# Rescheduling of the five engine streams: startup loads, RoPE of the next group, attention-times-V pieces, and the gate, expert and FFN steps of the previous group

A Trainium2 kernel in raw Bass, reviewed for correctness before it was run.

## The reference

~~~python
import numpy as np
import jax
import jax.numpy as jnp
def _softmax(x, axis=-1):
    return jax.nn.softmax(x, axis=axis)
def _gelu(x):
    return jax.nn.gelu(x, approximate=True)
def _silu(x):
    return jax.nn.silu(x)
def _sigmoid(x):
    return jax.nn.sigmoid(x)
def _layernorm(x, axis=-1, eps=1e-05):
    m = jnp.mean(x, axis=axis, keepdims=True)
    v = jnp.var(x, axis=axis, keepdims=True)
    return (x - m) / jnp.sqrt(v + eps)
def _scatter_add(tgt, idx, src, axis=0):
    return tgt.at[idx].add(src)
def _segment_sum(src, seg, n):
    return jax.ops.segment_sum(src, seg, n)
kernel_name = 'mk_adaln_attn_ffn_d1_seqx_r8_5a3939'
def setup_inputs(seed: int=0):
    np.random.seed(seed)
    _w = jnp.asarray
    def _rec_inputs():
        import jax
        import jax.numpy as jnp
        _rk = jax.random.key(seed)
        x = -7.109e-05 + 0.9999 * jax.random.normal(jax.random.fold_in(_rk, 1), (32, 32, 512), jnp.float32)
        _lenS = 32 - jax.random.randint(jax.random.fold_in(_rk, 7), (32,), 0, max(1, 32 // 4) + 1, jnp.int32)
        _lenS2 = 32 - jax.random.randint(jax.random.fold_in(_rk, 8), (32,), 0, max(1, 32 // 4) + 1, jnp.int32)
        itok_B_0_30 = jax.random.randint(jax.random.fold_in(_rk, 11), (32,), 0, 31, jnp.int32)
        itok_B_0_7 = jax.random.randint(jax.random.fold_in(_rk, 12), (32,), 0, 8, jnp.int32)
        return (x, itok_B_0_30, itok_B_0_7)
    x, itok_B_0_30, itok_B_0_7 = _rec_inputs()
    def _L0_cond_setup():
        import jax, jax.numpy as jnp
        import numpy as np
        B, C, D, T, S = (64, 32, 32, 512, 32)
        key = jax.random.key(seed)
        k1, k2, k3 = jax.random.split(key, 3)
        x = jax.random.normal(k1, (B, C, T), dtype=jnp.float32)
        subjects = jax.random.randint(k2, (B,), 0, S, dtype=jnp.int64)
        weights = jax.random.normal(k3, (S, C, D), dtype=jnp.float32) * (1.0 / np.sqrt(C))
        return {'x': x, 'subjects': subjects, 'weights': weights}
    _L0_cond_all = _L0_cond_setup()
    _L0_cond_in = {k: v for k, v in _L0_cond_all.items() if k in ('weights',)}
    del _L0_cond_all
    def _L0_attn_setup():
        import math
        import jax, jax.numpy as jnp
        import numpy as np
        def _rope_tables(T, h, dtype):
            pos = jnp.arange(T, dtype=jnp.float32)
            thetas = 1.0 / 10000.0 ** (jnp.arange(0, h, 2, dtype=jnp.float32) / h)
            pt = jnp.outer(pos, thetas)
            pt = jnp.concatenate([pt, pt], axis=-1)
            return (jnp.sin(pt).astype(dtype), jnp.cos(pt).astype(dtype))
        def _apply_rope(x, sin, cos):
            h = x.shape[-1]
            rot = jnp.concatenate([-x[..., h // 2:], x[..., :h // 2]], axis=-1)
            return x * cos + rot * sin
        key = jax.random.key(seed)
        ks = jax.random.split(key, 5)
        B, T, C = (2, 256, 512)
        s = 1.0 / math.sqrt(C)
        return {'x': jax.random.normal(ks[0], (B, T, C), dtype=jnp.float32), 'wq': jax.random.normal(ks[1], (C, C), dtype=jnp.float32) * s, 'wk': jax.random.normal(ks[2], (C, C), dtype=jnp.float32) * s, 'wv': jax.random.normal(ks[3], (C, C), dtype=jnp.float32) * s, 'wo': jax.random.normal(ks[4], (C, C), dtype=jnp.float32) * s}
    _L0_attn_all = _L0_attn_setup()
    _L0_attn_in = {k: v for k, v in _L0_attn_all.items() if k in ('wq', 'wk', 'wv', 'wo')}
    del _L0_attn_all
    def _L0_cond2_setup():
        import jax, jax.numpy as jnp
        import numpy as np
        TOP_K = 2
        LANG_BIAS = 5.0
        SCALING = 32.0 / 16.0
        LANGUAGE_PAD_ID = -1
        key = jax.random.key(seed)
        ks = jax.random.split(key, 6)
        B, T, D, O, E, R = (4, 256, 512, 512, 8, 16)
        x = jax.random.normal(ks[0], (B, T, D), dtype=jnp.float32)
        language_ids = jax.random.randint(ks[1], (B,), 0, E).astype(jnp.int64)
        W = jax.random.normal(ks[2], (O, D), dtype=jnp.float32) * (1.0 / np.sqrt(D))
        Wr = jax.random.normal(ks[3], (E, D), dtype=jnp.float32) * (1.0 / np.sqrt(D))
        A = jax.random.normal(ks[4], (E, R, D), dtype=jnp.float32) * (1.0 / np.sqrt(D))
        Bm = jax.random.normal(ks[5], (O, R), dtype=jnp.float32) * 0.0
        Bm = jnp.broadcast_to(Bm, (E, O, R)) + jax.random.normal(ks[5], (E, O, R), dtype=jnp.float32) * 0.02
        return {'x': x, 'language_ids': language_ids, 'W': W, 'Wr': Wr, 'A': A, 'B': Bm}
    _L0_cond2_all = _L0_cond2_setup()
    _L0_cond2_in = {k: v for k, v in _L0_cond2_all.items() if k in ('W', 'Wr', 'A', 'B')}
    del _L0_cond2_all
    def _L0_ffn_setup():
        import jax, jax.numpy as jnp
        import numpy as np
        B, L, H, Dh, M = (4, 256, 16, 32, 128)
        D = H * Dh
        key = jax.random.key(seed)
        kx, ku, kd, kp = jax.random.split(key, 4)
        x = jax.random.normal(kx, (B, L, D), dtype=jnp.float32)
        up = jax.random.normal(ku, (H, Dh, M), dtype=jnp.float32)
        down = jax.random.normal(kd, (H, M, Dh), dtype=jnp.float32)
        perm = jax.random.permutation(kp, D)
        return {'x': x, 'up': up, 'down': down, 'perm': perm}
    _L0_ffn_all = _L0_ffn_setup()
    _L0_ffn_in = {k: v for k, v in _L0_ffn_all.items() if k in ('up', 'down', 'perm')}
    del _L0_ffn_all
    return {'x': x, 'itok_B_0_30': itok_B_0_30, 'itok_B_0_7': itok_B_0_7, 'L0_cond_weights': _L0_cond_in['weights'], 'L0_attn_wq': _L0_attn_in['wq'], 'L0_attn_wk': _L0_attn_in['wk'], 'L0_attn_wv': _L0_attn_in['wv'], 'L0_attn_wo': _L0_attn_in['wo'], 'L0_cond2_W': _L0_cond2_in['W'], 'L0_cond2_Wr': _L0_cond2_in['Wr'], 'L0_cond2_A': _L0_cond2_in['A'], 'L0_cond2_B': _L0_cond2_in['B'], 'L0_ffn_up': _L0_ffn_in['up'], 'L0_ffn_down': _L0_ffn_in['down'], 'L0_ffn_perm': _L0_ffn_in['perm']}
def reference(x, itok_B_0_30, itok_B_0_7, L0_cond_weights, L0_attn_wq, L0_attn_wk, L0_attn_wv, L0_attn_wo, L0_cond2_W, L0_cond2_Wr, L0_cond2_A, L0_cond2_B, L0_ffn_up, L0_ffn_down, L0_ffn_perm):
    import jax
    import jax.numpy as jnp
    def _L0_cond_ref(x, subjects, weights):
        import jax, jax.numpy as jnp
        import numpy as np
        B, C, D, T, S = (64, 32, 32, 512, 32)
        w = weights[subjects]
        return jnp.einsum('bct,bcd->bdt', x, w)
    def _L0_attn_ref(x, wq, wk, wv, wo):
        import math
        import jax, jax.numpy as jnp
        import numpy as np
        def _rope_tables(T, h, dtype):
            pos = jnp.arange(T, dtype=jnp.float32)
            thetas = 1.0 / 10000.0 ** (jnp.arange(0, h, 2, dtype=jnp.float32) / h)
            pt = jnp.outer(pos, thetas)
            pt = jnp.concatenate([pt, pt], axis=-1)
            return (jnp.sin(pt).astype(dtype), jnp.cos(pt).astype(dtype))
        def _apply_rope(x, sin, cos):
            h = x.shape[-1]
            rot = jnp.concatenate([-x[..., h // 2:], x[..., :h // 2]], axis=-1)
            return x * cos + rot * sin
        B, T, C = x.shape
        n_head = 32
        h = C // n_head
        def proj(w):
            y = jnp.einsum('btc,dc->btd', x, w)
            return y.reshape(B, T, n_head, h).transpose(0, 2, 1, 3)
        q, k, v = (proj(wq), proj(wk), proj(wv))
        sin, cos = _rope_tables(T, h, x.dtype)
        q = _apply_rope(q, sin, cos)
        k = _apply_rope(k, sin, cos)
        scores = jnp.einsum('bnth,bnsh->bnts', q, k) * (1.0 / math.sqrt(h))
        causal = jnp.tril(jnp.ones((T, T), dtype=bool))
        scores = jnp.where(causal, scores, -jnp.inf)
        attn = jax.nn.softmax(scores, axis=-1)
        out = jnp.einsum('bnts,bnsh->bnth', attn, v)
        out = out.transpose(0, 2, 1, 3).reshape(B, T, C)
        return jnp.einsum('btc,dc->btd', out, wo)
    def _L0_cond2_ref(x, language_ids, W, Wr, A, B):
        import jax, jax.numpy as jnp
        import numpy as np
        TOP_K = 2
        LANG_BIAS = 5.0
        SCALING = 32.0 / 16.0
        LANGUAGE_PAD_ID = -1
        base = jnp.einsum('btd,od->bto', x, W)
        E = Wr.shape[0]
        logits = jnp.einsum('btd,ed->bte', x.astype(jnp.float32), Wr.astype(jnp.float32))
        expert_targets = language_ids
        valid = expert_targets >= 0
        tgt = jnp.where(valid, expert_targets, 0)
        bias = jax.nn.one_hot(tgt, E, dtype=logits.dtype) * LANG_BIAS
        bias = jnp.where(valid[:, None], bias, 0.0)
        logits = logits + bias[:, None, :]
        topw, topi = jax.lax.top_k(logits, TOP_K)
        weights = jax.nn.softmax(topw, axis=-1)
        gates = jnp.sum(jax.nn.one_hot(topi, E, dtype=weights.dtype) * weights[..., None], axis=-2)
        gates = gates.astype(x.dtype)
        h = jnp.einsum('btd,erd->bter', x, A)
        lora_out = jnp.einsum('bter,bte,eor->bto', h, gates, B)
        return base + SCALING * lora_out
    def _L0_ffn_ref(x, up, down, perm):
        import jax, jax.numpy as jnp
        import numpy as np
        B, L, H, Dh, M = (4, 256, 16, 32, 128)
        D = H * Dh
        b, l, Dm = x.shape
        h, d = (up.shape[0], up.shape[1])
        unperm = jnp.argsort(perm)
        t = x.reshape(b * l, Dm)
        t = t[:, perm]
        t = t.reshape(b * l, h, d)
        t = jnp.einsum('bhd,hdm->bhm', t, up)
        t = jax.nn.gelu(t, approximate=False)
        t = jnp.einsum('bhm,hmd->bhd', t, down)
        t = t.reshape(b * l, h * d)
        t = t[:, unperm]
        out = t.reshape(b, l, Dm)
        return out
    x = x + _L0_attn_ref(_L0_cond_ref(x, itok_B_0_30, L0_cond_weights), L0_attn_wq, L0_attn_wk, L0_attn_wv, L0_attn_wo)
    x = x + _L0_ffn_ref(_L0_cond2_ref(x, itok_B_0_7, L0_cond2_W, L0_cond2_Wr, L0_cond2_A, L0_cond2_B), L0_ffn_up, L0_ffn_down, L0_ffn_perm)
    return x
_drawn_inputs = setup_inputs
def setup_inputs(seed=0):
    import zlib
    import numpy as np
    out = dict(_drawn_inputs(seed))
    spreads = {}
    factors = {}
    for name, (base, spread) in spreads.items():
        noise = np.random.default_rng([zlib.crc32(name.encode()), seed]).standard_normal(out[name].shape)
        drawn = base * np.exp(spread * noise) if base else spread * noise
        out[name] = jnp.asarray(drawn.astype(out[name].dtype))
    for name, factor in factors.items():
        out[name] = (out[name] * factor).astype(out[name].dtype)
    return out
~~~

## The kernel before

This version passed the check below.

Parts that the change does not touch are left out, as marked.

~~~python
from contextlib import ExitStack
import numpy as np
import concourse.bass as bass
from concourse import mybir
F32 = mybir.dt.float32
F32R = mybir.dt.float32r
I32 = mybir.dt.int32
U32 = mybir.dt.uint32
ALU = mybir.AluOpType
ACT = mybir.ActivationFunctionType
AX_X = mybir.AxisListType.X
P = 128
B, T, D = 32, 32, 512
NH, HD = 32, 16
E, R = 8, 16
FH, FD, FM = 16, 32, 128
LANG_BIAS, SCALING = 5.0, 2.0
KC = D // P
TILES = B * T // P
BT = P // T
GT = 2
G = TILES // GT
N = GT * P
HC = P // HD
XS = 3
MASKED = -1.0e30
NEVER = -3.0e38
_AT = {}
_W = 0
# ... lines 30 to 33 left out
CW = _W
# ... lines 35 to 54 left out
def build(nc, x, subj, lang, wcond, wq, wk, wv, wo, w2, wr, wa, wb, up, down, perm, consts, cols, out):
    ctx = ExitStack()
    with ctx:
        def sb(name, shape, dt=F32):
            return ctx.enter_context(nc.sbuf_tensor(name, shape, dt))
        def sem(name):
            return ctx.enter_context(nc.semaphore(name))
        WT = {n: sb(f"{n}T", [P, 2, KC, D], F32R) for n in ("wq", "wk", "wv", "wo", "w2")}
# ... lines 63 to 124 left out
        rings = {r: [ctx.enter_context(nc.psum_tensor(f"ps_{r}{i}", [P, 512], F32)) for i in range(2)]
# ... lines 126 to 136 left out
        PREP = {"wq": 0, "wk": 4, "wv": 8, "wo": 12, "a": 16, "r": 17, "b": 18, "w2": 19}
        NPREP = 23
# ... lines 139 to 141 left out
        D_PREP = sum(n // 2 % 2 == 0 for n in range(NPREP))
        def Dd(g, k):
            return "D", D_PREP + 12 * g + k
        COND, Q, K_, V = 0, 2, 4, 6
        PV, WO, XT, LH, LT, GTR = 0, 2, 4, 6, 7, 8
        W_, UP, UN = 0, 2, 10
# ... lines 148 to 167 left out
        def wait_pv(eng, n):
            tile, c = n // 4, n % 4
            if c == 3:
                wait_full(eng, C(tile // GT, PV + tile % GT))
            else:
                eng.wait_ge(pv_done, 3 * tile + c + 1)
        def wait_down(eng, g, c):
            if c % 2:
                wait_full(eng, S_down(g, c // 2))
            else:
                eng.wait_ge(downed, 2 * g + c // 2 + 1)
        def s_full(item):
            return full[item[0]][item[1] % 2]
        def s_free(item):
            return free[item[0]][item[1] % 2]
        d_x = [sem(f"d_x{g}") for g in range(G)]
        d_cst, d_cols, d_ids, d_permc = sem("d_cst"), sem("d_cols"), sem("d_ids"), sem("d_permc")
        d_w = {n: sem(f"d_{n}") for n in ("wq", "wk", "wv", "wo", "w2")}
        d_lora, d_up, d_dn, d_wg = sem("d_lora"), sem("d_up"), sem("d_dn"), [sem(f"d_wg{g}") for g in range(G)]
        d_out = [sem(f"d_out{g}") for g in range(G)]
        idx_ready = sem("idx_ready")
        setup = sem("setup")
        wbd_ready = sem("wbd_ready")
# ... lines 191 to 197 left out
        summed, recip, normed, turned = sem("summed"), sem("recip"), sem("normed"), sem("turned")
        pbd_v, pbd_a, pv_done = sem("pbd_v"), sem("pbd_a"), sem("pv_done")
        o_hi = sem("o_hi")
        x1_hi = sem("x1_hi")
        h_ready, gstep, gex_ready = sem("h_ready"), sem("gstep"), sem("gex_ready")
        gap, gexp = sem("gap"), sem("gexp")
        hg_hi, hg_ready = sem("hg_hi"), sem("hg_ready")
        x2_hi = sem("x2_hi")
        downed = sem("downed")
        y_hi = sem("y_hi")
        x_d = x.rearrange("(g t b) c d -> g (b c) t d", g=G, t=GT)
        out_d = out.rearrange("(g t b) c d -> g (b c) t d", g=G, t=GT)
        w_d = {"wq": wq, "wk": wk, "wv": wv, "wo": wo}
        block = ctx.enter_context(nc.Block())
        @block.sync
        def _(sp):
            def load_x(g):
                sp.dma_start(xs[:, g % XS, :, :], x_d[g]).then_inc(d_x[g], 16)
            def load_w(name, dst):
                sp.dma_start(dst, w_d[name].rearrange("(c p) k -> p c k", p=P)).then_inc(d_w[name], 16)
            sp.dma_start(ids[:, 0, :], subj.partition_broadcast(P)).then_inc(d_ids, 16)
            sp.dma_start(ids[:, 1, :], lang.partition_broadcast(P)).then_inc(d_ids, 16)
            sp.dma_start(cst[:, :], consts).then_inc(d_cst, 16)
            load_w("wq", raw_q)
            load_w("wk", raw_k)
            load_x(0)
            load_w("wv", raw_v)
            with nc.allow_non_contiguous_dma(reason="512 indices, once"):
                sp.dma_start(permc[:, :], perm.rearrange("(c p) -> p c", p=P)).then_inc(d_permc, 16)
            load_w("wo", raw_o)
            wait_prep(sp, "wq")
            sp.dma_start(raw_a, wa.rearrange("e r d -> (e r) d")).then_inc(d_lora, 16)
            for c in range(KC):
                sp.dma_start(raw_b[:, c, :, :], wb[:, P * c:P * c + P, :].rearrange("e p r -> p e r")
                             ).then_inc(d_lora, 16)
            sp.dma_start(raw_r[0:E, :], wr).then_inc(d_lora, 16)
            sp.dma_start(raw_p, perm.partition_broadcast(P)).then_inc(d_lora, 16)
            sp.dma_start(colidx, cols.partition_broadcast(P)).then_inc(d_cols, 16)
            for j in range(4):
                sp.dma_start(raw_up[FD * j:FD * j + FD, :, :],
                             up.rearrange("(c j) d m -> j d c m", j=4)[j]).then_inc(d_up, 16)
            sp.dma_start(dn[:, :, :], down.rearrange("h m d -> m h d")).then_inc(d_dn, 16)
            wait_prep(sp, "wo")
            load_x(1)
            load_x(2)
            for g in range(G):
                for t in range(GT):
                    wait_read(sp, Dd(g, UN + t))
                sp.dma_start(out_d[g], xs[:, g % XS, :, :]).then_inc(d_out[g], 16)
                if g + XS < G:
                    sp.wait_ge(d_out[g], 16)
                    load_x(g + XS)
            for g in range(G):
                sp.wait_ge(d_out[g], 16)
        @block.gpsimd
        def _(pool):
            pool.memset(vz[:, :, :, :], 0.0).then_inc(vz_zero, 1)
            pool.wait_ge(idx_ready, 1)
            for t in range(TILES):
                pool.indirect_dma_start(out=wg[:, t, :], out_offset=None,
# ... lines 258 to 260 left out
            pool.wait_ge(d_permc, 16)
            wait_prep(pool, "wk")
            for c in range(KC):
                pool.indirect_dma_start(out=raw_w2[:, c, :], out_offset=None, in_=w2,
                                        in_offset=bass.IndirectOffsetOnAxis(
                                            ap=permc[:, c:c + 1].bitcast(U32), axis=0)
                                        ).then_inc(d_w["w2"], 16)
            def rope(g, i):
                n = 4 * g + i
                dst = (qr, kr)[i // 2][:, 2 * (i % 2):2 * (i % 2) + 2, :].rearrange("p c (b d) -> p (c b) d", d=T)
# ... lines 271 to 277 left out
            def k_blocks(g, t, c):
                n = 8 * g + 4 * t + c
                if n == 1:
                    pool.wait_ge(up_ready, 4)
                    pool.wait_ge(unperm_ready, KC)
                pool.wait_ge(roped, 4 * g + (4 if c >= 2 else 3))
                if n >= KC:
                    wait_scored(pool, n - KC)
# ... lines 286 to 291 left out
            def shift(g, i):
                n = 4 * g + i
                pool.wait_ge(maxed, n + 1)
                pool.tensor_tensor(pr[:, i, :, :], pr[:, i, :, :],
                                   mx[:, i, :].unsqueeze(2).to_broadcast([P, NH // 2, T]),
                                   ALU.subtract).then_inc(shifted, 1)
            def norm(g, i):
                n = 4 * g + i
                pool.wait_ge(recip, n + 1)
                pool.tensor_tensor(pr[:, i, :, :], pr[:, i, :, :],
                                   mx[:, i, :].unsqueeze(2).to_broadcast([P, NH // 2, T]),
                                   ALU.mult).then_inc(normed, 1)
            for i in range(4):
                rope(0, i)
            k_blocks(0, 0, 1)
            k_blocks(0, 0, 3)
            for g in range(G):
                k_blocks(g, 1, 1)
                shift(g, 0)
                k_blocks(g, 1, 3)
                shift(g, 1)
                shift(g, 2)
                shift(g, 3)
                for i in range(4):
                    norm(g, i)
                if g + 1 < G:
                    for i in range(4):
                        rope(g + 1, i)
                    k_blocks(g + 1, 0, 1)
                    k_blocks(g + 1, 0, 3)
        @block.tensor
        def _(pe):
            def mm3(dst, hi_l, lo_l, hi_r, lo_r, start, stop, skip=False):
                pe.matmul(dst, hi_l, hi_r, start=start, stop=False, skip_group_check=skip)
                pe.matmul(dst, hi_l, lo_r, start=False, stop=False, skip_group_check=skip)
                return pe.matmul(dst, lo_l, hi_r, start=False, stop=stop, skip_group_check=skip)
            def prep_w(name, raw):
                pe.wait_ge(d_w[name], 64 if name == "w2" else 16)
                if name == "wq":
                    pe.wait_ge(d_cst, 16)
                for k in range(KC):
                    it = prep(name, k)
                    wait_free(pe, it)
                    for c in range(KC):
                        last = pe.transpose(bank(it)[:, P * c:P * c + P], raw[:, c, P * k:P * k + P], ident)
                    last.then_inc(s_full(it), 1)
            def cond(g):
                pe.wait_ge(d_x[g], 16)
                pe.wait_ge(wbd_ready, g + 1)
                for t in range(GT):
                    it = A(g, COND + t)
                    wait_free(pe, it)
                    for c in range(KC):
                        last = pe.matmul(bank(it)[:, P * c:P * c + P], xs[:, g % XS, t, P * c:P * c + P],
                                         wbd[:, t, :, :], start=True, stop=True)
                    last.then_inc(s_full(it), 1)
            def qk(g, name, first, i):
                W = WT[name]
# ... lines 350 to 354 left out
                for h in range(2):
                    c = 2 * i + h
                    for k in range(KC):
                        last = mm3(bank(it)[:, N * h:N * h + N],
                                   W[:, 0, k, P * c:P * c + P], W[:, 1, k, P * c:P * c + P],
                                   xc[:, 0, k, :], xc[:, 1, k, :], k == 0, k == KC - 1)
                last.then_inc(s_full(it), 1)
            def v(g, t):
                it = A(g, V + t)
                wait_free(pe, it)
                W = WT["wv"]
                for k in range(KC):
                    last = mm3(bank(it)[:, :], xc[:, 0, k, P * t:P * t + P], xc[:, 1, k, P * t:P * t + P],
                               W[:, 0, k, :], W[:, 1, k, :], k == 0, k == KC - 1)
                last.then_inc(s_full(it), 1)
            def scores(g, i):
                t, half = i // 2, i % 2
                it = S_scores(g, i)
                wait_free(pe, it)
                pe.wait_ge(roped, 4 * g + 4)
                for c in (2 * half, 2 * half + 1):
                    n = 8 * g + 4 * t + c
                    pe.wait_ge((kbd_v, kbd_p)[c % 2], n // 2 + 1)
                    for b in range(BT):
                        at = P * t + T * b
                        last = pe.matmul(bank(it)[T * b:T * b + T, N * (c % 2):N * (c % 2) + N],
                                         qr[:, c, at:at + T], kbd[:, c, b, :], start=True, stop=True)
                    last.then_inc(scored if c % 2 == 0 else s_full(it), 1)
            def pv(g, t):
                it = C(g, PV + t)
                wait_free(pe, it)
                if t == 0:
                    for u in range(GT):
                        wait_read(pe, A(g, V + u))
                for c in range(KC):
                    n = 8 * g + 4 * t + c
                    pe.wait_ge(pbd_v, n + 1)
                    pe.wait_ge(pbd_a, n + 1)
                    for e in range(2):
                        for j in range(4):
                            last = pe.matmul(bank(it)[32 * j:32 * j + 32, P * c:P * c + P],
                                             vz[:, t, 4 * c + j, HD * e:HD * e + 2 * HD],
                                             pbd[:, c % 2, 2 * j + e, :, :],
                                             start=(e == 0), stop=(e == 1), skip_group_check=True)
                    last.then_inc(pv_done if c < KC - 1 else s_full(it), 1)
            def wo_proj(g, t):
                it = C(g, WO + t)
                wait_free(pe, it)
                wait_read(pe, C(g, PV + t))
                W = WT["wo"]
                for k in range(KC):
                    last = mm3(bank(it)[:, :], y2[:, 0, k, P * t:P * t + P], y2[:, 1, k, P * t:P * t + P],
                               W[:, 0, k, :], W[:, 1, k, :], k == 0, k == KC - 1)
                last.then_inc(s_full(it), 1)
            def turn_x1(g, t):
                it = C(g, XT + t)
                wait_free(pe, it)
                wait_read(pe, C(g, WO + t))
                for c in range(KC):
                    last = pe.transpose(bank(it)[:, P * c:P * c + P], xs[:, g % XS, t, P * c:P * c + P], ident)
                last.then_inc(s_full(it), 1)
            def lora_down(g):
                it = C(g, LH)
# ... lines 418 to 423 left out
                for k in range(KC):
                    last = mm3(bank(it)[0:E, N:2 * N], rT[:, 0, k, :], rT[:, 1, k, :],
                               x1[:, 0, k, :], x1[:, 1, k, :], k == 0, k == KC - 1)
                last.then_inc(s_full(it), 1)
            def turn_logits(g):
                it = C(g, LT)
                wait_free(pe, it)
                wait_read(pe, C(g, LH))
                for t in range(GT):
                    last = pe.transpose(bank(it)[:, E * t:E * t + E], lg[:, P * t:P * t + P], ident[0:E, 0:E])
                last.then_inc(s_full(it), 1)
            def turn_gates(g):
                it = C(g, GTR)
                wait_free(pe, it)
                pe.wait_ge(gex_ready, g + 1)
                for t in range(GT):
                    last = pe.transpose(bank(it)[:, P * t:P * t + P],
                                        gex[:, t, :, :].rearrange("p e r -> p (e r)"), ident)
                last.then_inc(s_full(it), 1)
            def experts_base(g, i):
                it = Dd(g, W_ + i)
                wait_free(pe, it)
                W = WT["w2"]
# ... lines 447 to 451 left out
            def experts_lora(g, i):
                it = Dd(g, W_ + i)
                pe.wait_ge(hg_ready, g + 1)
                for h in range(2):
                    c = 2 * i + h
                    last = mm3(bank(it)[:, N * h:N * h + N], bT[:, 0, P * c:P * c + P], bT[:, 1, P * c:P * c + P],
                               hg[:, 0, :], hg[:, 1, :], False, h == 1, skip=True)
                last.then_inc(s_full(it), 1)
            def ffn_up(g, i):
                it = Dd(g, UP + i)
# ... lines 462 to 464 left out
                for h in range(2):
                    j = 2 * (i % 2) + h
                    last = mm3(bank(it)[:, N * h:N * h + N], upP[:, 0, c, j, :], upP[:, 1, c, j, :],
                               y2[:, 0, c, :], y2[:, 1, c, :], True, True)
                last.then_inc(s_full(it), 1)
            def ffn_down(g, c):
                it = S_down(g, c // 2)
# ... lines 472 to 475 left out
                for j in range(4):
                    last = pe.matmul(bank(it)[32 * j:32 * j + 32, N * (c % 2):N * (c % 2) + N],
                                     dn[:, 4 * c + j, :], act[:, (2 * c + j // 2) % 4, j % 2, :],
                                     start=True, stop=True)
                last.then_inc(downed if c % 2 == 0 else s_full(it), 1)
            def unpermute(g, t):
                it = Dd(g, UN + t)
# ... lines 483 to 485 left out
                for c in range(KC):
                    for part in range(2):
                        last = pe.matmul(bank(it)[:, :], y2[:, part, c, P * t:P * t + P], unperm[:, c, :],
                                         start=(c == 0 and part == 0), stop=(c == KC - 1 and part == 1))
                last.then_inc(s_full(it), 1)
            def ffn(g):
                for i in range(4):
                    ffn_up(g, i)
# ... lines 494 to 501 left out
            prep_w("wq", raw_q)
            prep_w("wk", raw_k)
            cond(0)
            prep_w("wv", raw_v)
            wait_prep(pe, "wq")
            for i in range(2):
                qk(0, "wq", Q, i)
            wait_prep(pe, "wk")
            for i in range(2):
                qk(0, "wk", K_, i)
            wait_prep(pe, "wv")
            v(0, 0)
# ... lines 514 to 518 left out
            for k in range(KC):
                last = pe.transpose(bank(it)[:, P * k:P * k + P], raw_a[:, P * k:P * k + P], ident)
            last.then_inc(s_full(it), 1)
            it = prep("r")
            wait_free(pe, it)
            for k in range(KC):
                last = pe.transpose(bank(it)[:, E * k:E * k + E], raw_r[0:E, P * k:P * k + P], ident[0:E, 0:E])
            last.then_inc(s_full(it), 1)
            it = prep("b")
            wait_free(pe, it)
            pe.wait_ge(pick_ready, KC)
            for c in range(KC):
                last = pe.matmul(bank(it)[:, :], raw_b[:, c, :, :].rearrange("p e r -> p (e r)"), pick[:, c, :],
                                 start=(c == 0), stop=(c == KC - 1))
            last.then_inc(s_full(it), 1)
            for g in range(G):
                if g + 1 < G:
                    cond(g + 1)
                if g:
                    lora_down(g - 1)
                scores(g, 0)
                scores(g, 1)
                if g:
                    turn_logits(g - 1)
                    experts_base(g - 1, 0)
                else:
                    prep_w("w2", raw_w2)
                scores(g, 2)
                if g:
                    experts_base(g - 1, 1)
                scores(g, 3)
                if g:
                    turn_gates(g - 1)
                    experts_lora(g - 1, 0)
                    experts_lora(g - 1, 1)
                    ffn(g - 1)
                if g + 1 < G:
                    qk(g + 1, "wq", Q, 0)
                if g:
                    unpermute(g - 1, 0)
                    unpermute(g - 1, 1)
                if g + 1 < G:
                    qk(g + 1, "wq", Q, 1)
                    qk(g + 1, "wk", K_, 0)
                    qk(g + 1, "wk", K_, 1)
                pv(g, 0)
                pv(g, 1)
                if g + 1 < G:
                    v(g + 1, 0)
                if g == 0:
                    wait_prep(pe, "wo")
                wo_proj(g, 0)
                if g + 1 < G:
                    v(g + 1, 1)
                wo_proj(g, 1)
                turn_x1(g, 0)
                turn_x1(g, 1)
                if g == 0:
                    wait_prep(pe, "w2")
                    pe.wait_ge(up_ready, 4)
                    pe.wait_ge(unperm_ready, KC)
                    pe.wait_ge(d_dn, 16)
            lora_down(G - 1)
            turn_logits(G - 1)
            experts_base(G - 1, 0)
            experts_base(G - 1, 1)
            turn_gates(G - 1)
            experts_lora(G - 1, 0)
            experts_lora(G - 1, 1)
            ffn(G - 1)
            unpermute(G - 1, 0)
            unpermute(G - 1, 1)
        @block.scalar
        def _(sc):
            def copy(dst, src):
                return sc.activation(dst, src, ACT.Copy)
            def prep_his(name, n, dst):
                for k in range(n):
                    it = prep(name, k)
                    wait_full(sc, it)
                    copy(dst(k), bank(it)[:, 0:dst(k).free_size()]).then_inc(prep_hi, 1)
            def cond_hi(g, t):
                it = A(g, COND + t)
                wait_full(sc, it)
                copy(xc[:, 0, :, P * t:P * t + P], bank(it)[:, :].rearrange("p (c n) -> p c n", c=KC)
                     ).then_inc(xc_hi, 1)
            def v_out(g, t):
                it = A(g, V + t)
                if g == 0 and t == 0:
                    sc.wait_ge(vz_zero, 1)
                wait_full(sc, it)
                dst = vz[:, t, :, :].rearrange("p q (s f) -> p q s f", f=HD)[:, :, 0:3:2, :]
                copy(dst, bank(it)[:, :].rearrange("p (q s f) -> p q s f", s=2, f=HD)).then_inc(s_free(it), 1)
            def exp(g, i):
                sc.wait_ge(shifted, 4 * g + i + 1)
                sc.activation(pr[:, i, :, :], pr[:, i, :, :], ACT.Exp, scale=float(HD) ** -0.5
                              ).then_inc(exped, 1)
            def gate_exp(g):
                sc.wait_ge(gap, g + 1)
                sc.activation(e2, e2, ACT.Exp).then_inc(gexp, 1)
            def h_out(g):
                it = C(g, LH)
                wait_full(sc, it)
                copy(hs, bank(it)[:, 0:N]).then_inc(h_ready, 1)
            def probs_block(g, t, c):
                n = 8 * g + 4 * t + c
                sc.wait_ge(turned, 4 * g + 2 * t + c // 2 + 1)
                if n >= 2:
                    wait_pv(sc, n - 2)
                if n == 0:
                    wait_prep(sc, "b", 1)
                src = pT(2 * t + c // 2)[:, HC * (c % 2):HC * (c % 2) + HC, :]
                b = BT - 1
                sc.activation(pbd[:, c % 2, :, b, :], src, ACT.Copy, scale=con("seq")[:, b:b + 1]
                              ).then_inc(pbd_a, 1)
            def split_hi(it, dst, s):
                wait_full(sc, it)
                copy(dst, bank(it)[:, :].rearrange("p (c n) -> p c n", n=dst.shape[-1])).then_inc(s, 1)
            def gelu(g, i):
                it = Dd(g, UP + i)
                n = 8 * g + i
                wait_full(sc, it)
                if n >= 4:
                    wait_down(sc, (n - 4) // 8, (n - 4) % 8 // 2)
                sc.activation(act[:, i % 4, :, :], bank(it)[:, :].rearrange("p (h n) -> p h n", h=2), ACT.Gelu
                              ).then_inc(s_free(it), 1)
            def ffn(g):
                for i in range(2):
                    split_hi(Dd(g, W_ + i), y2[:, 0, 2 * i:2 * i + 2, :], x2_hi)
                for i in range(6):
                    gelu(g, i)
                split_hi(S_down(g, 0), y2[:, 0, 0:2, :], y_hi)
                gelu(g, 6)
                gelu(g, 7)
                split_hi(S_down(g, 1), y2[:, 0, 2:4, :], y_hi)
            prep_his("wq", KC, lambda k: WT["wq"][:, 0, k, :])
            prep_his("wk", KC, lambda k: WT["wk"][:, 0, k, :])
            cond_hi(0, 0)
            cond_hi(0, 1)
            prep_his("wv", KC, lambda k: WT["wv"][:, 0, k, :])
            v_out(0, 0)
            v_out(0, 1)
            prep_his("wo", KC, lambda k: WT["wo"][:, 0, k, :])
            prep_his("a", 1, lambda k: aT[:, 0, :, :].rearrange("p a b -> p (a b)"))
            prep_his("r", 1, lambda k: rT[:, 0, :, :].rearrange("p a b -> p (a b)"))
            prep_his("b", 1, lambda k: bT[:, 0, :])
            for g in range(G):
                if g + 1 < G:
                    cond_hi(g + 1, 0)
                    cond_hi(g + 1, 1)
                if g:
                    h_out(g - 1)
                exp(g, 0)
                exp(g, 1)
                if g:
                    gate_exp(g - 1)
                else:
                    prep_his("w2", KC, lambda k: WT["w2"][:, 0, k, :])
                exp(g, 2)
                exp(g, 3)
                if g:
                    ffn(g - 1)
                for c in range(KC):
                    probs_block(g, 0, c)
                probs_block(g, 1, 0)
                probs_block(g, 1, 1)
                split_hi(C(g, PV), y2[:, 0, :, 0:P], o_hi)
                probs_block(g, 1, 2)
                probs_block(g, 1, 3)
                split_hi(C(g, PV + 1), y2[:, 0, :, P:2 * P], o_hi)
                if g + 1 < G:
                    v_out(g + 1, 0)
                    v_out(g + 1, 1)
                for t in range(GT):
                    split_hi(C(g, XT + t), x1[:, 0, :, P * t:P * t + P], x1_hi)
            h_out(G - 1)
            gate_exp(G - 1)
            ffn(G - 1)
        @block.vector
        def _(ve):
            steps = [0]
            def step(ins):
                steps[0] += 1
                ins.then_inc(setup, 1)
                ve.wait_ge(setup, steps[0])
            def split_lo(it, hi, lo, s_hi, n_hi):
                ve.wait_ge(s_hi, n_hi)
                src = bank(it)[:, 0:hi.free_size()]
                if len(hi.shape) == 3:
                    src = src.rearrange("p (c n) -> p c n", n=hi.shape[-1])
                wait_full(ve, it)
                ve.tensor_tensor(lo, src, hi.bitcast(F32), ALU.subtract).then_inc(s_free(it), 1)
            def prep_los(name, n, w):
                for k in range(n):
                    it = prep(name, k)
# ... lines 714 to 717 left out
            def blocks(g):
# ... lines 719 to 724 left out
                i.then_inc(wbd_ready, 1)
            def rope(g, i):
                n = 4 * g + i
                it = A(g, (Q, K_)[i // 2] + i % 2)
# ... lines 729 to 731 left out
                if n:
                    ve.wait_ge(roped, n)
                half = HD // 2
                order = [(j + half) if j % HD < half else (j - half) for j in range(32)]
                ve.stream_shuffle(rot[:, :, :].rearrange("p c n -> p (c n)"), src, order).then_inc(rot_shuf, 1)
# ... lines 737 to 739 left out
            def k_blocks(g, t, c):
                n = 8 * g + 4 * t + c
                ve.wait_ge(roped, 4 * g + (4 if c >= 2 else 3))
                if n >= KC:
                    wait_scored(ve, n - KC)
# ... lines 745 to 770 left out
            def turn(g, i):
# ... lines 772 to 774 left out
                ve.transpose(pT(i), pr[:, i, :, :]).then_inc(turned, 1)
            def probs_blocks(g, t, c):
                n = 8 * g + 4 * t + c
                ve.wait_ge(turned, 4 * g + 2 * t + c // 2 + 1)
# ... lines 779 to 783 left out
                for b in range(BT - 1):
                    i = ve.tensor_scalar(pbd[:, c % 2, :, b, :], src, con("seq")[:, b:b + 1], None, ALU.mult)
                i.then_inc(pbd_v, 1)
            def o_lo(g, t):
                at = slice(P * t, P * t + P)
                split_lo(C(g, PV + t), y2[:, 0, :, at], y2[:, 1, :, at], o_hi, GT * g + t + 1)
# ... lines 790 to 803 left out
            def gate(ins):
                gsteps[0] += 1
                ins.then_inc(gstep, 1)
                ve.wait_ge(gstep, gsteps[0])
            def gates(g):
                it = C(g, LT)
                wide = [P, GT, E]
# ... lines 811 to 837 left out
            def gate_h(g):
# ... lines 839 to 845 left out
                ve.tensor_tensor(hg[:, 1, :], hgf, hg[:, 0, :].bitcast(F32), ALU.subtract).then_inc(hg_ready, 1)
            def x2_lo(g, i):
                at = slice(2 * i, 2 * i + 2)
                split_lo(Dd(g, W_ + i), y2[:, 0, at, :], y2[:, 1, at, :], x2_hi, 2 * g + i + 1)
            def y_lo(g, i):
                at = slice(2 * i, 2 * i + 2)
                split_lo(S_down(g, i), y2[:, 0, at, :], y2[:, 1, at, :], y_hi, 2 * g + i + 1)
            def add_ffn(g, t):
                it = Dd(g, UN + t)
                wait_full(ve, it)
                ve.tensor_tensor(xs[:, g % XS, t, :], bank(it)[:, :], xs[:, g % XS, t, :], ALU.add
                                 ).then_inc(s_free(it), 1)
            ve.wait_ge(d_ids, 32)
            ve.wait_ge(d_cst, 16)
            for b in range(BT):
                at = slice(T * b, T * b + T)
                i = ve.tensor_scalar(idx[at, :], ids[at, 0, b:B:BT], float(T), con("pos")[at, :],
                                     ALU.mult, ALU.add)
            i.then_inc(idx_ready, 1)
            for b in range(BT):
                at = slice(T * b, T * b + T)
                i = ve.tensor_copy(langf[at, :], ids[at, 1, b:B:BT])
            step(i)
            step(ve.tensor_tensor(bias, con("expert").unsqueeze(1).to_broadcast([P, TILES, E]),
                                  langf.unsqueeze(2).to_broadcast([P, TILES, E]), ALU.is_equal))
            step(ve.tensor_scalar(bias, bias, LANG_BIAS, None, ALU.mult))
            prep_los("wq", KC, lambda k, s: WT["wq"][:, s, k, :])
            blocks(0)
            prep_los("wk", KC, lambda k, s: WT["wk"][:, s, k, :])
            cond_lo(0, 0)
            cond_lo(0, 1)
            blocks(1)
            prep_los("wv", KC, lambda k, s: WT["wv"][:, s, k, :])
            ve.wait_ge(d_permc, 16)
            step(ve.tensor_copy(permf, permc[:, :]))
            ve.wait_ge(d_cols, 16)
            for c in range(KC):
                ve.tensor_scalar(unperm[:, c, :], colidx, permf[:, c:c + 1], None, ALU.is_equal
                                 ).then_inc(unperm_ready, 1)
            rope(0, 0)
            rope(0, 1)
            ve.wait_ge(d_up, 64)
            for j in range(4):
                ve.tensor_scalar(upP[:, 0, :, j, :], raw_up, con("seq")[:, j:j + 1], None, ALU.mult
                                 ).then_inc(up_hi, 1)
            rope(0, 2)
            for j in range(4):
                ve.wait_ge(up_hi, j + 1)
                ve.scalar_tensor_tensor(out=upP[:, 1, :, j, :], in0=raw_up, scalar=con("seq")[:, j:j + 1],
                                        in1=upP[:, 0, :, j, :].bitcast(F32), op0=ALU.mult, op1=ALU.subtract
                                        ).then_inc(up_ready, 1)
            rope(0, 3)
            wait_prep(ve, "wv")
            ve.wait_ge(d_lora, 16 * (3 + KC))
# ... lines 900 to 903 left out
            k_blocks(0, 0, 2)
            prep_los("wo", KC, lambda k, s: WT["wo"][:, s, k, :])
            prep_los("a", 1, lambda k, s: aT[:, s, :, :].rearrange("p a b -> p (a b)"))
            prep_los("r", 1, lambda k, s: rT[:, s, :, :].rearrange("p a b -> p (a b)"))
            prep_los("b", 1, lambda k, s: bT[:, s, :])
            for g in range(G):
                if g + 1 < G:
                    cond_lo(g + 1, 0)
                    cond_lo(g + 1, 1)
                    if g + 2 < G:
                        blocks(g + 2)
                if g:
                    logits_out(g - 1)
                k_blocks(g, 1, 0)
                mask_max(g, 0)
                k_blocks(g, 1, 2)
                mask_max(g, 1)
                if g:
                    gates(g - 1)
                else:
                    prep_los("w2", KC, lambda k, s: WT["w2"][:, s, k, :])
                mask_max(g, 2)
                if g:
                    gate_h(g - 1)
                mask_max(g, 3)
                if g:
                    x2_lo(g - 1, 0)
                sums(g, 0)
                if g:
                    x2_lo(g - 1, 1)
                sums(g, 1)
                turn(g, 0)
                sums(g, 2)
                turn(g, 1)
                sums(g, 3)
                turn(g, 2)
                turn(g, 3)
                if g:
                    y_lo(g - 1, 0)
                probs_blocks(g, 0, 0)
                probs_blocks(g, 0, 1)
                if g:
                    y_lo(g - 1, 1)
                if g + 1 < G:
                    rope(g + 1, 0)
                if g:
                    add_ffn(g - 1, 0)
                    add_ffn(g - 1, 1)
                if g + 1 < G:
                    for i in range(1, 4):
                        rope(g + 1, i)
                probs_blocks(g, 0, 2)
                probs_blocks(g, 0, 3)
                probs_blocks(g, 1, 0)
                probs_blocks(g, 1, 1)
                o_lo(g, 0)
                probs_blocks(g, 1, 2)
                probs_blocks(g, 1, 3)
                o_lo(g, 1)
                add_x(g, 0)
                if g + 1 < G:
                    k_blocks(g + 1, 0, 0)
                    k_blocks(g + 1, 0, 2)
                add_x(g, 1)
                x1_lo(g, 0)
                x1_lo(g, 1)
            logits_out(G - 1)
            gates(G - 1)
            gate_h(G - 1)
            x2_lo(G - 1, 0)
            x2_lo(G - 1, 1)
            y_lo(G - 1, 0)
            y_lo(G - 1, 1)
            add_ffn(G - 1, 0)
            add_ffn(G - 1, 1)
_INS = ["x", "itok_B_0_30", "itok_B_0_7", "L0_cond_weights", "L0_attn_wq", "L0_attn_wk", "L0_attn_wv",
        "L0_attn_wo", "L0_cond2_W", "L0_cond2_Wr", "L0_cond2_A", "L0_cond2_B", "L0_ffn_up", "L0_ffn_down",
        "L0_ffn_perm"]
def kernel(**inputs):
# ... lines 983 to 987 left out
    def give(name, a):
        a = np.ascontiguousarray(a)
        arrays[name] = a
        args.append(nc.dram_tensor(name, a.shape, mybir.dt.from_np(a.dtype), kind="ExternalInput").ap())
# ... lines 992 to 995 left out
    args.append(nc.dram_tensor("out_0", (B, T, D), F32, kind="ExternalOutput").ap())
# ... lines 997 to 1000 left out
~~~

## The change

The change reorders work to shorten stalls without altering any arithmetic. The small id and constant loads move to the ScalarE queue, and the first x load waits until the gather indices exist. `pv` is cut into one call per 128-column piece so that TensorE can interleave it with `unpermute`, `qk` and `v`. Gate, expert and x2 steps of group g-1 run earlier in loop g, and the RoPE steps of group g+1 are spread between the probability blocks.

~~~diff
--- before.py
+++ after.py
@@ -214,13 +214,11 @@
             def load_x(g):
                 sp.dma_start(xs[:, g % XS, :, :], x_d[g]).then_inc(d_x[g], 16)
             def load_w(name, dst):
                 sp.dma_start(dst, w_d[name].rearrange("(c p) k -> p c k", p=P)).then_inc(d_w[name], 16)
-            sp.dma_start(ids[:, 0, :], subj.partition_broadcast(P)).then_inc(d_ids, 16)
-            sp.dma_start(ids[:, 1, :], lang.partition_broadcast(P)).then_inc(d_ids, 16)
-            sp.dma_start(cst[:, :], consts).then_inc(d_cst, 16)
             load_w("wq", raw_q)
             load_w("wk", raw_k)
+            sp.wait_ge(idx_ready, 1)
             load_x(0)
             load_w("wv", raw_v)
             with nc.allow_non_contiguous_dma(reason="512 indices, once"):
                 sp.dma_start(permc[:, :], perm.rearrange("(c p) -> p c", p=P)).then_inc(d_permc, 16)
@@ -311,12 +309,16 @@
                 k_blocks(g, 1, 3)
                 shift(g, 1)
                 shift(g, 2)
                 shift(g, 3)
-                for i in range(4):
-                    norm(g, i)
-                if g + 1 < G:
-                    for i in range(4):
+                norm(g, 0)
+                norm(g, 1)
+                if g == 0:
+                    rope(1, 0)
+                norm(g, 2)
+                norm(g, 3)
+                if g + 1 < G:
+                    for i in range(1 if g == 0 else 0, 4):
                         rope(g + 1, i)
                     k_blocks(g + 1, 0, 1)
                     k_blocks(g + 1, 0, 3)
         @block.tensor
@@ -379,25 +381,23 @@
                         at = P * t + T * b
                         last = pe.matmul(bank(it)[T * b:T * b + T, N * (c % 2):N * (c % 2) + N],
                                          qr[:, c, at:at + T], kbd[:, c, b, :], start=True, stop=True)
                     last.then_inc(scored if c % 2 == 0 else s_full(it), 1)
-            def pv(g, t):
+            def pv(g, t, c):
                 it = C(g, PV + t)
-                wait_free(pe, it)
-                if t == 0:
-                    for u in range(GT):
-                        wait_read(pe, A(g, V + u))
-                for c in range(KC):
-                    n = 8 * g + 4 * t + c
-                    pe.wait_ge(pbd_v, n + 1)
-                    pe.wait_ge(pbd_a, n + 1)
-                    for e in range(2):
-                        for j in range(4):
-                            last = pe.matmul(bank(it)[32 * j:32 * j + 32, P * c:P * c + P],
-                                             vz[:, t, 4 * c + j, HD * e:HD * e + 2 * HD],
-                                             pbd[:, c % 2, 2 * j + e, :, :],
-                                             start=(e == 0), stop=(e == 1), skip_group_check=True)
-                    last.then_inc(pv_done if c < KC - 1 else s_full(it), 1)
+                if c == 0:
+                    wait_free(pe, it)
+                    wait_read(pe, A(g, V + t))
+                n = 8 * g + 4 * t + c
+                pe.wait_ge(pbd_v, n + 1)
+                pe.wait_ge(pbd_a, n + 1)
+                for e in range(2):
+                    for j in range(4):
+                        last = pe.matmul(bank(it)[32 * j:32 * j + 32, P * c:P * c + P],
+                                         vz[:, t, 4 * c + j, HD * e:HD * e + 2 * HD],
+                                         pbd[:, c % 2, 2 * j + e, :, :],
+                                         start=(e == 0), stop=(e == 1), skip_group_check=True)
+                last.then_inc(pv_done if c < KC - 1 else s_full(it), 1)
             def wo_proj(g, t):
                 it = C(g, WO + t)
                 wait_free(pe, it)
                 wait_read(pe, C(g, PV + t))
@@ -536,36 +536,52 @@
                     cond(g + 1)
                 if g:
                     lora_down(g - 1)
                 scores(g, 0)
-                scores(g, 1)
                 if g:
                     turn_logits(g - 1)
                     experts_base(g - 1, 0)
+                scores(g, 1)
+                if g:
+                    experts_base(g - 1, 1)
                 else:
                     prep_w("w2", raw_w2)
                 scores(g, 2)
                 if g:
-                    experts_base(g - 1, 1)
+                    turn_gates(g - 1)
                 scores(g, 3)
                 if g:
-                    turn_gates(g - 1)
                     experts_lora(g - 1, 0)
                     experts_lora(g - 1, 1)
                     ffn(g - 1)
                 if g + 1 < G:
                     qk(g + 1, "wq", Q, 0)
                 if g:
+                    pv(g, 0, 0)
                     unpermute(g - 1, 0)
+                    pv(g, 0, 1)
                     unpermute(g - 1, 1)
+                    pv(g, 0, 2)
                 if g + 1 < G:
                     qk(g + 1, "wq", Q, 1)
+                if g == 0:
+                    pv(g, 0, 0)
+                    pv(g, 0, 1)
+                else:
+                    pv(g, 0, 3)
+                if g + 1 < G:
                     qk(g + 1, "wk", K_, 0)
+                if g == 0:
+                    pv(g, 0, 2)
+                    pv(g, 0, 3)
+                pv(g, 1, 0)
+                if g + 1 < G:
                     qk(g + 1, "wk", K_, 1)
-                pv(g, 0)
-                pv(g, 1)
+                pv(g, 1, 1)
                 if g + 1 < G:
                     v(g + 1, 0)
+                pv(g, 1, 2)
+                pv(g, 1, 3)
                 if g == 0:
                     wait_prep(pe, "wo")
                 wo_proj(g, 0)
                 if g + 1 < G:
@@ -641,17 +657,21 @@
                 if n >= 4:
                     wait_down(sc, (n - 4) // 8, (n - 4) % 8 // 2)
                 sc.activation(act[:, i % 4, :, :], bank(it)[:, :].rearrange("p (h n) -> p h n", h=2), ACT.Gelu
                               ).then_inc(s_free(it), 1)
-            def ffn(g):
+            def x2_his(g):
                 for i in range(2):
                     split_hi(Dd(g, W_ + i), y2[:, 0, 2 * i:2 * i + 2, :], x2_hi)
+            def ffn(g):
                 for i in range(6):
                     gelu(g, i)
                 split_hi(S_down(g, 0), y2[:, 0, 0:2, :], y_hi)
                 gelu(g, 6)
                 gelu(g, 7)
                 split_hi(S_down(g, 1), y2[:, 0, 2:4, :], y_hi)
+            sc.dma_start(ids[:, 0, :], subj.partition_broadcast(P)).then_inc(d_ids, 16)
+            sc.dma_start(cst[:, :], consts).then_inc(d_cst, 16)
+            sc.dma_start(ids[:, 1, :], lang.partition_broadcast(P)).then_inc(d_ids, 16)
             prep_his("wq", KC, lambda k: WT["wq"][:, 0, k, :])
             prep_his("wk", KC, lambda k: WT["wk"][:, 0, k, :])
             cond_hi(0, 0)
             cond_hi(0, 1)
@@ -668,32 +688,36 @@
                     cond_hi(g + 1, 1)
                 if g:
                     h_out(g - 1)
                 exp(g, 0)
+                if g:
+                    gate_exp(g - 1)
                 exp(g, 1)
-                if g:
-                    gate_exp(g - 1)
-                else:
+                if g == 0:
                     prep_his("w2", KC, lambda k: WT["w2"][:, 0, k, :])
                 exp(g, 2)
+                if g:
+                    x2_his(g - 1)
                 exp(g, 3)
                 if g:
                     ffn(g - 1)
                 for c in range(KC):
                     probs_block(g, 0, c)
                 probs_block(g, 1, 0)
+                split_hi(C(g, PV), y2[:, 0, :, 0:P], o_hi)
                 probs_block(g, 1, 1)
-                split_hi(C(g, PV), y2[:, 0, :, 0:P], o_hi)
                 probs_block(g, 1, 2)
                 probs_block(g, 1, 3)
+                if g + 1 < G:
+                    v_out(g + 1, 0)
                 split_hi(C(g, PV + 1), y2[:, 0, :, P:2 * P], o_hi)
                 if g + 1 < G:
-                    v_out(g + 1, 0)
                     v_out(g + 1, 1)
                 for t in range(GT):
                     split_hi(C(g, XT + t), x1[:, 0, :, P * t:P * t + P], x1_hi)
             h_out(G - 1)
             gate_exp(G - 1)
+            x2_his(G - 1)
             ffn(G - 1)
         @block.vector
         def _(ve):
             steps = [0]
@@ -869,10 +893,10 @@
             step(ve.tensor_tensor(bias, con("expert").unsqueeze(1).to_broadcast([P, TILES, E]),
                                   langf.unsqueeze(2).to_broadcast([P, TILES, E]), ALU.is_equal))
             step(ve.tensor_scalar(bias, bias, LANG_BIAS, None, ALU.mult))
             prep_los("wq", KC, lambda k, s: WT["wq"][:, s, k, :])
+            prep_los("wk", KC, lambda k, s: WT["wk"][:, s, k, :])
             blocks(0)
-            prep_los("wk", KC, lambda k, s: WT["wk"][:, s, k, :])
             cond_lo(0, 0)
             cond_lo(0, 1)
             blocks(1)
             prep_los("wv", KC, lambda k, s: WT["wv"][:, s, k, :])
@@ -915,50 +939,62 @@
                 if g:
                     logits_out(g - 1)
                 k_blocks(g, 1, 0)
                 mask_max(g, 0)
+                if g:
+                    gates(g - 1)
                 k_blocks(g, 1, 2)
                 mask_max(g, 1)
-                if g:
-                    gates(g - 1)
-                else:
+                if g == 0:
                     prep_los("w2", KC, lambda k, s: WT["w2"][:, s, k, :])
                 mask_max(g, 2)
                 if g:
                     gate_h(g - 1)
                 mask_max(g, 3)
                 if g:
                     x2_lo(g - 1, 0)
+                    x2_lo(g - 1, 1)
                 sums(g, 0)
-                if g:
-                    x2_lo(g - 1, 1)
                 sums(g, 1)
                 turn(g, 0)
+                if g == 0:
+                    rope(1, 0)
                 sums(g, 2)
                 turn(g, 1)
+                if g == 0:
+                    probs_blocks(g, 0, 0)
+                    probs_blocks(g, 0, 1)
                 sums(g, 3)
+                if g == 0:
+                    rope(1, 1)
                 turn(g, 2)
                 turn(g, 3)
                 if g:
                     y_lo(g - 1, 0)
-                probs_blocks(g, 0, 0)
-                probs_blocks(g, 0, 1)
-                if g:
+                    probs_blocks(g, 0, 0)
+                    probs_blocks(g, 0, 1)
                     y_lo(g - 1, 1)
-                if g + 1 < G:
-                    rope(g + 1, 0)
+                    if g + 1 < G:
+                        rope(g + 1, 0)
+                probs_blocks(g, 0, 2)
                 if g:
                     add_ffn(g - 1, 0)
+                probs_blocks(g, 0, 3)
+                if g:
                     add_ffn(g - 1, 1)
-                if g + 1 < G:
-                    for i in range(1, 4):
-                        rope(g + 1, i)
-                probs_blocks(g, 0, 2)
-                probs_blocks(g, 0, 3)
-                probs_blocks(g, 1, 0)
+                    if g + 1 < G:
+                        rope(g + 1, 1)
+                    probs_blocks(g, 1, 0)
+                    if g + 1 < G:
+                        rope(g + 1, 2)
+                else:
+                    rope(g + 1, 2)
+                    probs_blocks(g, 1, 0)
+                o_lo(g, 0)
                 probs_blocks(g, 1, 1)
-                o_lo(g, 0)
                 probs_blocks(g, 1, 2)
+                if g + 1 < G:
+                    rope(g + 1, 3)
                 probs_blocks(g, 1, 3)
                 o_lo(g, 1)
                 add_x(g, 0)
                 if g + 1 < G:
~~~

## The check

The check is the build for the chip, then a run in the instruction-level simulator with its race detector on. The run must end, and the outputs must be finite and agree with the reference within bounds. The ways it can end:

A. it passes
B. a data race: two accesses to the same memory (SBUF, PSUM or DRAM) that nothing orders, a PSUM bank conflict among them
C. a semaphore race: a wait that different increments can meet, or an increment or clear that is not ordered with a wait and can change what the wait sees
D. deadlock or hang: instructions wait on each other for ever, whether the build finds the cycle, the simulator stops, or the run times out
E. NaN or inf turns up in an output or on the way
F. wrong values: finite, but they differ from the reference by more than the check allows
G. a read of memory that was never written or still holds another tile's data, or an access out of bounds
H. the build refuses the kernel: no space, an operand or instruction that the hardware rules do not allow, or a check of the builder such as low-precision accumulation
I. the chip stops the program with an error

## The review, before the run

**Ring order.** Banks are handed out by item index, so each ring must be used in index order.
- A: `cond(g+1)`, Q0, Q1, K0, K1, V0, V1. Unchanged.
- C: LH, LT, GTR of g-1, then PV0, PV1, WO0, WO1, XT. Unchanged.
- D: W0, W1, UP, UN. Unchanged.
- S: four scores of g, then the downs of g-1. Unchanged.

So the `wait_free` and `wait_full` counts keep their meaning.

**vz reuse (riskiest).** `v(g+1, 0)` now precedes `pv(g, 1, 2)` and `pv(g, 1, 3)`, and `v_out(g+1, 0)` precedes the PV+1 split. `v_out(g+1, 0)` writes only `vz[:, 0]`. The outstanding pieces read only `vz[:, 1]`. All `pv(g, 0, *)` are finished, and ScalarE has already waited for PV0 full. `v(g+1, 1)` comes after `pv(g, 1, 3)`, and `v_out(g+1, 1)` follows the PV+1 split. Safe. The narrower `wait_read(pe, A(g, V + t))` covers exactly the slot read.

**y2 reuse.** y2 holds x2, then y, then o. `split_hi(C(g, PV), ...)` waits on an increment made by `pv(g, 0, 3)`. Both `unpermute(g-1, *)` calls precede that on TensorE, so y is no longer read. `x2_his(g-1)` waits for `experts_lora`, which is behind `wo_proj(g-1, 1)`. Safe.

**pbd, two slots.** Block n waits for pv n-2 on ScalarE; the matching VectorE lines are hidden and unchanged. The order n = 0..7 is unchanged on both writers. `pv_done` gets three increments per tile, matching `3 * tile + c + 1`. The early blocks 0 and 1 at g=0 need `turned >= 1`, set by `turn(0, 0)`.

**qr, kr, rot.** VectorE reaches `rope(1, 0)` after `mask_max(0, 3)`, so all scores of group 0 have been read out of qr. Pool reaches it after `norm(0, 1)`, whose `recip` wait carries the same order. `roped` still rises in order 4, 5, 6, 7, guarding rot. Every group issues each RoPE index once on both engines; `range(1 if g == 0 else 0, 4)` matches the insertion.

**Deadlock, g=0.** Pool `rope(1, 0)` follows `norm(0, 1)`, which needs `recip >= 2`. `sums(0, 1)` precedes VectorE's `rope(1, 0)`. VectorE `rope(1, 1)` needs `roped >= 5`, available before `norm(0, 2)`. Q0 and Q1 are issued before any pv. K0 needs pv 0 and 1, whose blocks precede `rope(1, 2)`. K1 needs `pv(0, 1, 0)`, whose block precedes `rope(1, 3)`.

**Deadlock, g=1..3.**
- VectorE `gates(g-1)` waits for `gate_exp`, behind `exp(g, 0)` only; that needs `mask_max(g, 0)`, already issued.
- `turn_gates` waits for `gates` and precedes `scores(g, 3)`; `k_blocks(g, 1, 2)` follows `gates`.
- `x2_his` needs `gate_h`, which precedes `mask_max(g, 3)`; nothing there needs `exp(g, 3)`.
- `unpermute(g-1, 0)` needs `y_lo(g-1, 1)`, behind blocks 0 and 1, which wait only on the last group's pv.
- `v(g+1, 0)` needs K0 released by `rope(g+1, 2)`, issued before block (1,1). ScalarE has issued its blocks up to (1,3) before it stops for V0.

No cycle.

**Startup.** `d_ids` gets 2×16 against a wait of 32, and `d_cst` 16 against 16, both from one queue. `idx_ready` depends only on these, so SP cannot block itself. `blocks(0)` after `prep_los("wk")` is fine because TensorE runs `cond(0)` after both preps.

**PSUM accumulation.** Each pv piece keeps its e=0/e=1 pairs together. The Trainium skill's PSUM page says a first matmul clears the bits of its bank and quadrants and not the data. Other banks used in between therefore do no harm, and earlier columns survive.

**Numerics and shapes.** No operand, dtype or formula changes.

**Least trusted.** The buffer behind `pT(i)` and the hidden waits of `turn` and `rope`: an alias there could break under the earlier `rope(1, 0)` and early blocks at g=0. The old order already ran RoPE with `pT(1..3)` live, and VectorE has passed `prep_los("b")` and `prep_los("w2")`, so the likely aliases are closed.

A 0.86, B 0.06, C 0.01, D 0.04, E 0.005, F 0.01, G 0.005, H 0.005, I 0.005.

Forecast: A.

## The result

The version passed the check.

## Which parts matter

Each of these was run through the same check:

- the change without its part at lines 218 to 318 (from `sp.dma_start(ids[:, 0, :], subj.partition_broadcast(P)).then_inc(d_ids`) of the kernel before: failed with a data race ("RaceCondition: Single-core race (core 0) / WRITE(ids) without proper synchronization with prior op WRITE(ids) that updates d_ids to 16, but this WRITE only waited on d_ids >= 0. Both are SDMA packets (numbered per (queue, engine) ring, over the whole run, in the order their producers registered them): prior is packets on HWDGE queue of SP (qSPDynamicHW) engines 0,1,2,3,4,5,6,7,8,9,10,11,12,13,14,15 (#0 on engine 0); current is packets on HWDGE queue of Activation (qActDynamicHW) engines 0,1,2,3,4,5,6,7,8,9,10,11,12,13,14,15 (#0 on engine 0): different DM")
- the change without its part at lines 654 to 678 (from `prep_his("wq", KC, lambda k: WT["wq"][:, 0, k, :])`) of the kernel before: deadlocked ("DeadlockException: Deadlock detected! / simulate(): machine quiescent with 49 timeline(s) still parked — deadlock: /   core 0 I-2548: parked on SemWait { wait: SyncWait { sync_type: semaphore, id: 106, ant_name: Some("D0_full"), wait_mode: sem_ge_imm, wait_value: Some(1), wait_reg: None }, receive_overhead_ns: 8 }")

## Why

**Result and runs.** The version passed. Two runs, each with one part left out, bear on it. Both show chiefly that the startup load move has two ends that must go together.

**Startup loads.** The change deletes three loads from SP and adds the same three to ScalarE, ahead of `prep_his("wq", ...)`. VectorE's `ve.wait_ge(d_ids, 32)` equals two increments of 16, and `d_cst` gets one 16. Both `ids` loads share `d_ids`, but the wait asks for their full sum, so no partial completion can meet it. They write disjoint slices, `ids[:, 0, :]` and `ids[:, 1, :]`.

- Without the part at lines 218 to 318, SP kept its loads while ScalarE issued them too. The tool reported `WRITE(ids)` against `prior op WRITE(ids)`, one on the SP queue and one on the Activation queue, with nothing ordering them. That variant also lacked the new SP wait and the Pool reorder; the report does not concern them.
- Without the part at lines 654 to 678, neither queue held the loads. In code order, ScalarE's first act is the full-wait in `prep_his("wq", ...)`. TensorE stands earlier in that chain, in `prep_w("wq", raw_q)` at `pe.wait_ge(d_cst, 16)`, before any transpose. VectorE stands at `ve.wait_ge(d_ids, 32)`, and SP at `sp.wait_ge(idx_ready, 1)` after the wq and wk loads. Nobody raises `d_cst` or `d_ids`, so this is a missing producer and not a cycle. The printed wait on `D0_full` for 1 fits ScalarE waiting for the first prep bank, though the tool names no engine. The same part holds the `gate_exp` move and the in-loop `x2_his(g - 1)` calls, which this run never reached.

In the full change, the new SP wait is safe. `idx_ready` needs only `ids` and `cst`, which ScalarE issues before it waits on anything.

**vz.** `v_out(g + 1, 0)` overwrites `vz[:, 0]` before the PV1 split. It waits for `v(g + 1, 0)`, which TensorE issues after every `pv(g, 0, c)`. The pieces still to come, `pv(g, 1, 2)` and `pv(g, 1, 3)`, read `vz[:, 1]`. Moving `v_out(g + 1, 1)` up as well and `v(g + 1, 1)` before them would have left a write unordered against those reads (not run).

**y2.** The o split into `y2` waits for PV0 full, raised by `pv(g, 0, 3)`. TensorE has both `unpermute(g - 1, t)` calls before that, so y has been read.

**pbd.** Two slots serve eight blocks per group, and on ScalarE block n waits for pv n-2; VectorE's lines for this are left out above. `pv_done` rises three times per tile, matching `3 * tile + c + 1`. Splitting `pv` kept both the count and the order.

**Early RoPE at g = 0.** Pool does `norm(0, 0)`, `norm(0, 1)`, `rope(1, 0)`. VectorE does its `rope(1, 0)` after `mask_max(0, 3)`, when the group's scores have been consumed. VectorE's `rope(1, 1)` needs `roped` at 5, which Pool gives before `norm(0, 2)`. `range(1 if g == 0 else 0, 4)` keeps each index issued once; a start of 0 would have run `rope(1, 0)` twice on Pool (not run).

**Gates.** In loop g, VectorE's `gates(g - 1)` follows `mask_max(g, 0)`, and ScalarE's `gate_exp(g - 1)` follows `exp(g, 0)`. TensorE's `turn_logits(g - 1)` follows `scores(g, 0)`. None needs a later score. With `gate_exp` left after `exp(g, 1)`, VectorE would wait in `gates` before `mask_max(g, 1)`, on which `exp(g, 1)` depends, so that pair would deadlock (inferred, since the body of `gates` is mostly left out; not run alone).

**Not settled.** No run isolates the TensorE, VectorE or Pool reorders. The bodies of `rope`, `turn`, `gates`, `mask_max`, `sums` and `pT` are partly or wholly left out above, so their ordering is read from names, visible waits and the pass. Any gain in time is not shown.

## On a chip

The pass covers the simulator's ordering and values; no run on a chip is shown, nor any timing. The Trainium skill's DMA page says DMAs from different issuing engines share the same 16 DMA engines, so the move to ScalarE's queue mainly saves issue time, and whether the startup gets shorter is open.

## The review in hindsight

The forecast was right. The deciding steps were concrete. The startup count, "`d_ids` gets 2×16 against a wait of 32", is the place that both left-out runs bear on: with the loads on both queues they raced, with them on neither queue the machine stopped. The `vz` step separated `vz[:, 0]` from the `vz[:, 1]` still being read. The `y2` step placed both `unpermute` calls before `pv(g, 0, 3)`. The deadlock walk put the main waiters and producers in code order for g=0 and for the later groups.

One argument was thinner than it looked. For the early `rope(1, 0)` the review leaned on "The old order already ran RoPE with `pT(1..3)` live". In the new order `turn(g, 0)` comes before `rope(1, 0)` and the first `probs_blocks` come after it, so VectorE's own reads of `pT(0)` are still to come there, while in the old order VectorE had made them before `rope(1, 0)`. The quoted precedent does not name that case, though ScalarE's `probs_block` reads of `pT(0)` could still be pending in the old order too. The review did name this buffer as least trusted, and its definition is left out above, so it could not be closed from the printed lines; the pass closes it in the simulator.

## What to carry to other kernels

When a load moves to another queue, check that the old issue is gone and the new one is present, and that increments still sum to the wait: both left-out runs failed on this, one as a race and one as a stop. The Trainium skill's DMA page says that only the full completion count shows that all of a DMA's data has landed. When several engine streams are reordered together, list for each moved step its waiter and its producer in code order on every engine, and treat the first trip separately if it has its own branch.
